# A change to a kernel

A Trainium2 kernel in raw Bass for eight cores. Each change is traced through the code before it is run; then its result is given, and at the end why.

## The inputs

From the reference program:

~~~python
kernel_name = 'mk_prb_d1_jaxref_1024_598236'
def setup_inputs(seed: int = 0):
    np.random.seed(seed)
    _w = jnp.asarray
    def _L0_attn_setup():
        import jax, jax.numpy as jnp
        import numpy as np
        D = 1024
        key = jax.random.key(seed)
        ks = jax.random.split(key, 7)
        s = D ** (-0.5)
        return {'x': jax.random.normal(ks[0], (8, 2048, D), dtype=jnp.float32), 'Wq': jax.random.normal(ks[1], (D, D), dtype=jnp.float32) * s, 'bq': jax.random.normal(ks[2], (D,), dtype=jnp.float32) * 0.01, 'Wk': jax.random.normal(ks[3], (D, D), dtype=jnp.float32) * s, 'bk': jax.random.normal(ks[4], (D,), dtype=jnp.float32) * 0.01, 'Wv': jax.random.normal(ks[5], (D, D), dtype=jnp.float32) * s, 'bv': jax.random.normal(ks[6], (D,), dtype=jnp.float32) * 0.01}
    _L0_attn_in = _L0_attn_setup()
    def _L0_ffn_setup():
        import jax, jax.numpy as jnp
        import numpy as np
        B, S, H, E = (2, 8192, 1024, 8)
        SCALE = 0.5
        key = jax.random.key(seed)
        k1, k2 = jax.random.split(key)
        x = jax.random.normal(k1, (B, S, H), dtype=jnp.float32)
        gate_w = jax.random.normal(k2, (E, H), dtype=jnp.float32) * 0.02
        coeff = SCALE * (1.0 + 0.05 * jnp.arange(E, dtype=jnp.float32))
        expert_w = coeff[:, None, None] * jnp.eye(H, dtype=jnp.float32)
        return {'x': x, 'gate_w': gate_w, 'expert_w': expert_w}
    _L0_ffn_in = _L0_ffn_setup()
    _d = {
        "L0_attn_x": _L0_attn_in["x"],
        "L0_attn_Wq": _L0_attn_in["Wq"],
        "L0_attn_bq": _L0_attn_in["bq"],
        "L0_attn_Wk": _L0_attn_in["Wk"],
        "L0_attn_bk": _L0_attn_in["bk"],
        "L0_attn_Wv": _L0_attn_in["Wv"],
        "L0_attn_bv": _L0_attn_in["bv"],
        "L0_ffn_gate_w": _L0_ffn_in["gate_w"],
        "L0_ffn_expert_w": _L0_ffn_in["expert_w"],
    }
    _x0 = _d["L0_attn_x"]
    _d["L0_attn_x"] = jax.random.normal(jax.random.fold_in(jax.random.key(seed), 1), (8, 4096, 1024), dtype=_x0.dtype)
    del _x0
    return _d
~~~

## The kernel

This version passes the check below. Parts that the changes do not touch are left out, as marked.

~~~python
import contextlib
import numpy as np
import ml_dtypes
import concourse.bass as bass
import concourse.mybir as mybir
from concourse.bass_utils import run_bass_kernel_spmd
F32 = mybir.dt.float32
BF16 = mybir.dt.bfloat16
U32 = mybir.dt.uint32
U8 = mybir.dt.uint8
Act = mybir.ActivationFunctionType
Alu = mybir.AluOpType
AX = mybir.AxisListType.X
S = 4096
D = 1024
E = 8
NT = S // 128
NB = S // 256
NP = 16 * NB
LEAD = 20
NX = 39
C0 = 104
R0 = 90
ROUTE_AT = {R0 + s: k for k, s in enumerate((0, 2, 3, 4, 5, 6, 7, 9))}
PRE = 8
G0 = -16
def half(n):
    return 2 * C0 + 1 + 8 * n
def units_before(c):
    if c <= 0:
        return PRE + max(0, c - G0) * 5 // 8
    return min(4 * NT, units_before(0) + c * 5 // 4)
def early(i):
    return i % 2 == 0 and 12 <= i
T_AT = {half(n): n for n in range(NX)}
H0_AT = {half(n) + 2: n for n in range(NX)}
H1_AT = {half(n) + 4: n for n in range(NX)}
BASE_AT = {c + 1: u // 4 for c in range(G0, NP)
           for u in range(units_before(c), units_before(c + 1)) if u % 4 == 3}
BASE_AT[-LEAD] = 1
LAST = max(NP, half(NX - 1) // 2 + 6)
GROUPS = [(i,) for i in range(4)] + [(i, i + 1) for i in range(4, NT, 2)]
STAT_AFTER = {2: 4, 3: 5, 4: 6, 5: 7}
STAT_AFTER.update({i: i // 2 + 5 for i in range(6, NT - 6, 2)})
def sub_step(b, k):
    return 16 * b + (-3, -2, -1)[k] if k < 3 else 16 * b + 2 * k - 5
SUB_AT = {sub_step(b, k): 8 * b + k for b in range(NB) for k in range(8)}
def build_nc():
    nc = bass.Bass("TRN2", target_bir_lowering=False, dynamic_dma_scratch_size=4096)
    def ext(name, shape, dt=F32):
        return nc.dram_tensor(name, shape, dt, kind="ExternalInput").ap()
# ... lines 52 to 56 left out
    gw_h = ext("gwb", [128, E * D])
# ... lines 58 to 66 left out
    out_h = nc.dram_tensor("out", [S + 128, D], F32, kind="ExternalOutput").ap()
    s_Q = nc.dram_tensor("s_Q", [NB, 128, 2048], BF16, kind="Internal").ap()
    s_xnb = nc.dram_tensor("s_xnb", [S + 128, D], BF16, kind="Internal").ap()
    s_W = nc.dram_tensor("s_W", [E * 256, 4096], BF16, kind="Internal").ap()
    base = 4224
    RB = base + 131072
    def at(name, shape, dt, off):
        return nc.alloc_sbuf_tensor_at(name, shape, dt, offset=off)
    V = at("V", [128, NT * D], BF16, base)
    xnT = at("xnT", [128, NT * D], BF16, base + 65536)
# ... lines 77 to 81 left out
    ZB = RB + 61440
# ... lines 83 to 88 left out
    xnb = at("xnb", [128, 4 * D], BF16, RB + 73728)
# ... lines 90 to 92 left out
    px1 = at("px1", [128, 3 * D], F32, RB + 49152)
    G1 = at("G1", [128, 3 * D], F32, ZB)
    G2 = at("G2", [128, 4 * D], F32, ZB + 12288)
    px = at("px", [128, 2 * D], F32, ZB)
    xn2 = at("xn2", [128, 2 * D], BF16, ZB + 8192)
    rc = at("rc_s", [128, 288], F32, ZB)
    tri = at("tri_s", [128, 256], BF16, ZB + 1152)
    mxr = at("mxr", [128, 32], F32, ZB + 1664)
# ... lines 101 to 117 left out
    xg = at("xg", [128, D], BF16, ZB + 16384)
    xgT = at("xgT", [128, D], BF16, ZB + 18432)
    ye = at("ye", [128, 2 * D], F32, ZB + 20480)
    SB = ZB + 28672
    ident = at("ident", [128, 128], F32, SB)
    identb = at("identb", [128, 128], BF16, SB + 512)
    logit = at("logit", [128, 256], F32, SB + 768)
    mv = at("mv", [128, 64], F32, SB + 1792)
    cq = at("cq", [128, 32], F32, SB + 1792)
    nmean = at("nmean", [128, 32], F32, SB + 2048)
    rstd = at("rstd", [128, 32], F32, SB + 2176)
    nmr = at("nmr", [128, 32], F32, SB + 2304)
# ... lines 130 to 133 left out
    vb = at("vb", [128, 9], F32, SB + 2592)
# ... lines 135 to 139 left out
    linv = at("linv", [128, 2], F32, SB + 2816)
# ... lines 141 to 144 left out
    V3 = V[:].rearrange("p (t f) -> p t f", t=NT)
# ... lines 146 to 148 left out
    EPS, ZERO, ONE = cst[:, 0:1], cst[:, 1:2], cst[:, 2:3]
# ... lines 150 to 152 left out
    def slot(j):
        o = 512 * (j % LEAD)
        return ring[:, o:o + 512]
    def ptile(c, t, q):
        o = 1024 * (c % LEAD) + 256 * t + 128 * q
        return ringP[:, o:o + 128]
    with contextlib.ExitStack() as es:
        def sem(name):
            return es.enter_context(nc.semaphore(name))
        pO = [es.enter_context(nc.psum_tensor(f"pO{q}", [128, D], F32)) for q in range(2)]
        pS = es.enter_context(nc.psum_tensor("pS", [128, D], F32))
        pM = es.enter_context(nc.psum_tensor("pM", [128, 512], F32))
        pE = es.enter_context(nc.psum_tensor("pE", [128, 512], F32))
        pMb = pM[:].bitcast(BF16)
        pEb = pE[:].bitcast(BF16)
# ... lines 168 to 177 left out
        a_rstd = sem("a_rstd")
        p_nmr = sem("p_nmr")
        a_xnb = sem("a_xnb")
        a_xn2 = sem("a_xn2")
        st_xnb = [sem(f"st_xnb{p}") for p in range(2)]
        t_tp = sem("t_tp")
        a_xnT = sem("a_xnT")
        t_V = sem("t_V")
        v_V = sem("v_V")
        t_u = sem("t_u")
# ... lines 188 to 191 left out
        t_M = sem("t_M")
        a_M = sem("a_M")
        t_vb = sem("t_vb")
        v_vb = sem("v_vb")
        t_Q = sem("t_Q")
        a_Q = sem("a_Q")
        st_Q = [sem(f"st_Q{p}") for p in range(2)]
# ... lines 199 to 201 left out
        ld_g2 = sem("ld_g2")
        ld_g7 = sem("ld_g7")
        v_g2 = sem("v_g2")
        ld_rx = [sem(f"ld_rx{p}") for p in range(2)]
        v_rd = sem("v_rd")
        p_rs1 = sem("p_rs1")
        a_base = sem("a_base")
        st_base = [sem(f"st_base{p}") for p in range(2)]
        ld_Qb = [sem(f"ld_Qb{p}") for p in range(2)]
        t_S = sem("t_S")
        a_S = sem("a_S")
# ... lines 213 to 217 left out
        v_sub = sem("v_sub")
        a_P = sem("a_P")
        t_PV = sem("t_PV")
        p_add = sem("p_add")
        p_sum = sem("p_sum")
        p_fold = sem("p_fold")
        t_l = sem("t_l")
        v_l = sem("v_l")
        a_O = sem("a_O")
        st_out = sem("st_out")
# ... lines 228 to 238 left out
        t_H = sem("t_H")
        a_y = sem("a_y")
        st_y = [sem(f"st_y{p}") for p in range(2)]
        blk = es.enter_context(nc.Block("main"))
        @blk.sync
        def _(sy):
            def load_x(i):
                p = i % 6
                sy.dma_start(xin[:, p * D:(p + 1) * D],
                             x_h[i * 128:(i + 1) * 128, :]).then_inc(ld_x[p], 16)
            def g_row(e):
                return gw_h[:, e * D:(e + 1) * D]
            load_x(0)
# ... lines 252 to 262 left out
            def x_used(i):
                sy.wait_ge(a_xnb, i + 1)
                if early(i):
                    sy.wait_ge(v_x, (i - 12) // 2 + 1)
            for i in range(NT - 6):
                x_used(i)
                load_x(i + 6)
                if i == 3:
                    sy.dma_start(gx[:], g_row(1)).then_inc(ld_gx, 16)
                    sy.dma_start(g0x[:], g_row(0)).then_inc(ld_gx, 16)
            def load_px(i):
                p = (i + 2) % 3
                if i >= 3:
                    sy.wait_ge(v_pd, i - 2)
                sy.dma_start(px1[:, p * D:(p + 1) * D],
                             x_h[i * 128:(i + 1) * 128, :]).then_inc(ld_px[p], 16)
            for i in (26, 27, 28, 29):
                x_used(i)
            load_px(0)
            for k, e in ((2, 0), (0, 2), (1, 3)):
                sy.dma_start(G1[:, k * D:(k + 1) * D], g_row(e)).then_inc(ld_g1, 16)
            x_used(30)
            load_px(1)
            x_used(31)
            for i in range(2, NT):
                load_px(i)
                if i == 5:
                    sy.wait_ge(t_tp, NT)
                    sy.wait_ge(v_V, NT)
                    for k in range(3):
                        sy.dma_start(G2[:, k * D:(k + 1) * D],
                                     g_row(4 + k)).then_inc(ld_g2, 16)
            sy.dma_start(s_xnb[S:S + 128, :], zb_h).then_inc(ld_z, 16)
            sy.dma_start(out_h[S:S + 128, :], zf_h).then_inc(ld_z, 16)
            def load_rx(i):
                p = i % 2
                if i >= 2:
                    sy.wait_ge(st_base[p], 16 * (i // 2))
                sy.dma_start(px[:, p * D:(p + 1) * D],
                             x_h[i * 128:(i + 1) * 128, :]).then_inc(ld_rx[p], 16)
            sy.wait_ge(v_pd, NT)
            sy.dma_start(G2[:, 3 * D:4 * D], g_row(7)).then_inc(ld_g7, 16)
            load_rx(0)
            load_rx(1)
            for i in range(NT):
                p = i % 2
                sy.wait_ge(a_base, i + 1)
                sy.dma_start(out_h[i * 128:(i + 1) * 128, :],
                             px[:, p * D:(p + 1) * D]).then_inc(st_base[p], 16)
                sy.dma_start(s_xnb[i * 128:(i + 1) * 128, :],
                             xn2[:, p * D:(p + 1) * D]).then_inc(st_xnb[p], 16)
                if i + 2 < NT:
                    load_rx(i + 2)
            for p in range(2):
                sy.wait_ge(st_base[p], 16 * 16)
                sy.wait_ge(st_xnb[p], 16 * 16)
            sy.dma_start(rc[:], rc_h).then_inc(ld_rc, 16)
            sy.dma_start(tri[:], tri_h).then_inc(ld_rc, 16)
            sy.wait_ge(ld_z, 32)
        @blk.gpsimd
        def _(g):
            def load_wqk(n):
                wt, wh = (Wq, wq_h) if n < 8 else (Wk, wk_h)
                k = n % 8
                g.dma_start(wt[:, k * D:(k + 1) * D],
                            wh[k * 128:(k + 1) * 128, :]).then_inc(ld_wqk, 16)
            g.wait_ge(ld_x[0], 16)
            for k in range(8):
                g.dma_start(Wv[:, k * D:(k + 1) * D],
                            wv_h[k * 128:(k + 1) * 128, :]).then_inc(ld_wv[k], 16)
            for k, ts in enumerate(GROUPS):
                g.wait_ge(a_rstd, k + 1)
                cs = slice(ts[0], ts[-1] + 1)
                g.tensor_tensor(nmr[:, cs], nmean[:, cs], rstd[:, cs],
                                op=Alu.mult).then_inc(p_nmr, 1)
                if k >= 5:
                    load_wqk(k - 5)
# ... lines 340 to 343 left out
            g.tensor_scalar(rs1[:], rstd[:], 1.0, 1.0, op0=Alu.mult,
                            op1=Alu.add).then_inc(p_rs1, 1)
            def cast_w(n):
                r = slice(64 * n, 64 * n + 64)
                g.dma_start(s_W[r, :].rearrange("r (k f) -> (r k) f", f=D),
                            ew_h[r, :].rearrange("r (k f) -> (r k) f", f=D)
                            ).then_inc(cw, 16)
            adds = 0
            def psum(G):
# ... lines 353 to 360 left out
                else:
                    g.wait_ge(p_sum, G)
                    g.tensor_tensor(acc[:], acc[:], P0, op=Alu.add).then_inc(p_add, 1)
                    adds += 1
                    g.wait_ge(p_add, adds)
                    g.tensor_tensor(acc[:], acc[:], P1, op=Alu.add).then_inc(p_sum, 1)
                if G % 8 == 7:
                    g.wait_ge(p_sum, G + 1)
                    g.tensor_tensor(acc[:, 0:256], acc[:, 0:256], acc[:, 256:512],
                                    op=Alu.add).then_inc(p_fold, 1)
            added = 0
            scattered = 0
            def all_scattered():
                if scattered >= 1:
                    g.wait_ge(st_y[0], 16 * ((scattered + 1) // 2))
                if scattered >= 2:
                    g.wait_ge(st_y[1], 16 * (scattered // 2))
            def add_out(b, q):
                i = 2 * b + q
                g.wait_ge(a_O, i + 1)
                g.dma_start(out_h[i * 128:(i + 1) * 128, :], stag[:, q * D:(q + 1) * D],
                            accum_op=Alu.add).then_inc(st_out, 16)
            def gather_w(n, h):
                if n >= 1:
                    g.wait_ge(t_H, 2 * (n - 1) + h + 1)
                g.indirect_dma_start(
                    We[:, h * 4096:(h + 1) * 4096], None,
                    s_W, bass.IndirectOffsetOnAxis(widx[:, 2 * n + h:2 * n + h + 1], 0)
                ).then_inc(ld_w[h], 16)
            def gather_x(n):
                if n >= 1:
                    g.wait_ge(t_xT, n)
                g.indirect_dma_start(
                    xg[:], None, s_xnb, bass.IndirectOffsetOnAxis(perm[:, n:n + 1], 0)
                ).then_inc(ld_xg, 16)
            def scatter_y(n):
                g.wait_ge(a_y, 2 * n + 2)
                g.wait_ge(st_out, 16 * added)
                all_scattered()
                g.indirect_dma_start(
                    out_h, bass.IndirectOffsetOnAxis(perm[:, n:n + 1], 0),
                    ye[:, (n % 2) * D:(n % 2 + 1) * D], None,
                    compute_op=Alu.add).then_inc(st_y[n % 2], 16)
            for c in range(-LEAD, LAST + 1):
                G = (c + 3) // 2
                if c % 2 == 1 and 0 <= G < 8 * NB and G % 8 > 1:
                    psum(G)
# ... lines 408 to 413 left out
                    cast_w(n)
                if c == R0 + 10:
                    g.wait_ge(v_perm, 1)
                    for p in range(2):
                        g.wait_ge(st_xnb[p], 16 * 16)
                    g.wait_ge(ld_z, 32)
                    gather_x(0)
                    g.wait_ge(v_perm, 2)
                    g.wait_ge(cw, 16 * 32)
                    gather_w(0, 0)
                    gather_w(0, 1)
                    for p in range(2):
                        g.wait_ge(st_base[p], 16 * 16)
                for h in (2 * c - 1, 2 * c):
                    if h in T_AT and T_AT[h] + 1 < NX:
                        gather_x(T_AT[h] + 1)
                    if h in H0_AT and H0_AT[h] + 1 < NX:
                        gather_w(H0_AT[h] + 1, 0)
                    if h in H1_AT and H1_AT[h] + 1 < NX:
                        gather_w(H1_AT[h] + 1, 1)
                for h in (2 * c - 2, 2 * c - 1):
                    if h in H1_AT:
                        scatter_y(H1_AT[h])
                        scattered += 1
                if c % 16 == 0 and 16 <= c <= NP:
                    b = c // 16 - 1
                    for p in range(2):
                        g.wait_ge(st_base[p], 16 * (b + 1))
                    all_scattered()
                    add_out(b, 0)
                    add_out(b, 1)
                    added += 2
            g.wait_ge(st_out, 32 * NB)
            g.wait_ge(st_y[0], 16 * 20)
            g.wait_ge(st_y[1], 16 * 19)
        @blk.vector
        def _(v):
# ... lines 451 to 453 left out
            v.memset(logit[:], 0.0)
            def stat(k):
                ts = GROUPS[k]
                for i in ts:
                    p = i % 6
                    v.wait_ge(ld_x[p], 16 * (i // 6 + 1))
                    if i >= 4:
                        v.drain()
                    for h in range(2):
                        o = (i % 4) * 12 + 6 * h
                        v.bn_stats(st6[:, o:o + 6],
                                   xin[:, p * D + h * 512:p * D + (h + 1) * 512])
                v.drain()
                for i in ts:
                    o = (i % 4) * 12
                    v.bn_aggr(mv[:, 2 * i:2 * i + 2], st6[:, o:o + 12])
                v.drain()
                a, b = ts[0], ts[-1] + 1
                mvk = mv[:, 2 * a:2 * b].rearrange("p (i m) -> p i m", m=2)
                v.tensor_scalar(nmean[:, a:b], mvk[:, :, 0], -1.0, None,
                                op0=Alu.mult).then_inc(v_stat, 1)
            def unit(xt, row, i, out):
                v.drain()
                v.scalar_tensor_tensor(dump[:], xt, nmean[:, i:i + 1], row,
                                       op0=Alu.add, op1=Alu.mult, accum_out=out)
            def pass1(i):
                p = (i + 2) % 3
                v.wait_ge(ld_px[p], 16 * (i // 3 + 1))
                xt = px1[:, p * D:(p + 1) * D]
                if not early(i):
                    unit(xt, gx[:], i, logit[:, 8 * i + 1:8 * i + 2])
                unit(xt, G1[:, 0:D], i, logit[:, 8 * i + 2:8 * i + 3])
                unit(xt, G1[:, D:2 * D], i, logit[:, 8 * i + 3:8 * i + 4])
                v.drain()
                v.sem_inc(v_pd, 1)
            for k in range(4):
                stat(k)
            v.wait_ge(ld_bv, 16)
            pV = [pO[0], pO[1], pS]
            for i in range(NT):
                v.wait_ge(t_V, i + 1)
                v.tensor_tensor(V[:, i * D:(i + 1) * D], pV[i % 3][:], bvb[:],
                                op=Alu.add).then_inc(v_V, 1)
                if i in STAT_AFTER:
                    stat(STAT_AFTER[i])
                if i == 6:
                    v.wait_ge(ld_gx, 32)
                    v.tensor_tensor(gx[:], gx[:], g0x[:], op=Alu.subtract).then_inc(v_gx, 1)
                if i == 8:
# ... lines 503 to 517 left out
                    pass1(0)
            for i in range(1, NT):
                pass1(i)
                if i == 9:
                    v.wait_ge(t_vb, 1)
                    v.tensor_copy(vb[:], pM[:, 0:9])
                    v.drain()
                    v.tensor_scalar(cq[:], pM[:, 16:48], vb[:, 8:9], None,
                                    op0=Alu.add).then_inc(v_vb, 1)
            v.wait_ge(ld_g2, 48)
            for k in range(4):
                if k == 3:
                    v.wait_ge(ld_g7, 16)
                op = v.tensor_tensor(G2[:, k * D:(k + 1) * D], G2[:, k * D:(k + 1) * D],
                                     G1[:, 2 * D:3 * D], op=Alu.subtract)
            op.then_inc(v_g2, 1)
            def unit2(u):
                i, r = divmod(u, 4)
                p = i % 2
                if r == 0:
                    v.wait_ge(ld_rx[p], 16 * (i // 2 + 1))
                unit(px[:, p * D:(p + 1) * D], G2[:, r * D:(r + 1) * D], i,
                     logit[:, 8 * i + 4 + r:8 * i + 5 + r])
                if r == 3:
                    v.drain()
                    v.sem_inc(v_rd, 1)
# ... lines 544 to 561 left out
            def rowmax(b):
                v.wait_ge(t_mT, b + 1)
                v.tensor_reduce(mx[:], pM[:, 0:256].rearrange("p (q k) -> p q k", q=2),
                                axis=AX, op=Alu.max)
                v.drain()
                v.tensor_tensor(mx[:], mx[:], cq[:, 2 * b:2 * b + 2], op=Alu.add)
                v.drain()
                v.tensor_tensor(mx[:], mx[:], cq[:, 2 * b:2 * b + 2],
                                op=Alu.subtract).then_inc(v_mx, 1)
            def sub(G):
                if G % 8 == 0:
                    v.wait_ge(t_mB, G // 8 + 1)
                o = 512 * ((2 * G) % LEAD)
                s4 = ring[:, o:o + 1024].rearrange("p (t q) -> p t q", t=4)
                v.tensor_tensor(s4, s4, pM[:, 256:512].unsqueeze(1).to_broadcast([128, 4, 256]),
                                op=Alu.subtract).then_inc(v_sub, 1)
# ... lines 578 to 592 left out
            def mid(ap, n):
                return ap.unsqueeze(1).to_broadcast([128, n, ap.shape[1]])
            def last(ap, n):
                return ap.unsqueeze(2).to_broadcast([128, ap.shape[1], n])
# ... lines 597 to 681 left out
            for c in range(-LEAD, LAST + 1):
                if c % 16 == 14 and 0 <= c < NP:
                    v.wait_ge(t_l, c // 16 + 1)
                    v.reciprocal(linv[:], pM[:, 0:2]).then_inc(v_l, 1)
                first = c in SUB_AT and SUB_AT[c] % 8 == 0
                if c in SUB_AT and not first:
# ... lines 688 to 695 left out
                    unit2(u)
                if c in ROUTE_AT:
                    route(ROUTE_AT[c])
        @blk.scalar
        def _(a):
            a.wait_ge(v_cst, 1)
            a.activation(lnv[:, 0:1], EPS, Act.Ln, bias=EPS, scale=1.0)
            def small(k):
                b, e = GROUPS[k][0], GROUPS[k][-1] + 1
                a.wait_ge(v_stat, k + 1)
                mvk = mv[:, 2 * b:2 * e].rearrange("p (i m) -> p i m", m=2)
                a.drain()
                a.activation(lnv[:, 0:e - b], mvk[:, :, 1], Act.Ln, bias=EPS, scale=1.0)
                a.drain()
                a.activation(rstd[:, b:e], lnv[:, 0:e - b], Act.Exp, bias=ZERO,
                             scale=-0.5).then_inc(a_rstd, 1)
            def norm(i):
                if i < 4:
                    a.wait_ge(p_nmr, i + 1)
                elif i % 2 == 0:
                    a.wait_ge(p_nmr, i // 2 + 3)
                if i >= 4:
                    a.wait_ge(t_tp, i - 3)
                a.activation(xnb[:, (i % 4) * D:(i % 4 + 1) * D],
                             xin[:, (i % 6) * D:(i % 6 + 1) * D], Act.Identity,
                             bias=nmr[:, i:i + 1], scale=rstd[:, i:i + 1]
                             ).then_inc(a_xnb, 1)
            tpb = [pMb, pEb]
            def keep(i):
                a.wait_ge(t_tp, i + 1)
                a.copy(xnT[:, i * D:(i + 1) * D], tpb[i % 2][:]).then_inc(a_xnT, 1)
            small(0)
            norm(0)
            small(1)
            norm(1)
            keep(0)
            small(2)
            norm(2)
            keep(1)
            small(3)
            norm(3)
            keep(2)
            keep(3)
            small(4)
            norm(4)
            norm(5)
# ... lines 742 to 752 left out
            a.wait_ge(t_u, 1)
            a.copy(ub[:], pM[:, 48:56]).then_inc(a_u, 1)
            pX = [pO[0], pO[1], pS]
            for c in range(8):
                a.wait_ge(t_M, c + 1)
                a.copy(Mt[:, c * D:(c + 1) * D], pX[c % 3][:]).then_inc(a_M, 1)
            bank = [pO[0][:, 0:512], pO[0][:, 512:D], pO[1][:, 0:512], pO[1][:, 512:D],
                    pS[:, 0:512], pS[:, 512:D]]
            a.wait_ge(p_rs1, 1)
            def base(i):
                p = i % 2
                a.wait_ge(v_rd, i + 1)
                if i >= 2:
                    a.wait_ge(st_xnb[p], 16 * (i // 2))
                xp = px[:, p * D:(p + 1) * D]
                a.activation(xn2[:, p * D:(p + 1) * D], xp, Act.Identity,
                             bias=nmr[:, i:i + 1], scale=rstd[:, i:i + 1]
                             ).then_inc(a_xn2, 1)
                a.wait_ge(a_xn2, i + 1)
                a.activation(xp, xp, Act.Identity, bias=nmr[:, i:i + 1],
                             scale=rs1[:, i:i + 1]).then_inc(a_base, 1)
            a.wait_ge(v_vb, 1)
            for k in range(64):
                gq, j = divmod(k, 8)
                a.wait_ge(t_Q, k + 1)
# ... lines 778 to 784 left out
                a.activation(dst, bank[k % 6].rearrange("p (a q) -> p a q", a=2),
                             Act.Identity, bias=vb[:, j:j + 1], scale=1.0).then_inc(a_Q, 1)
                if j == 7 and gq >= 1:
                    a.wait_ge(a_Q, k + 1)
# ... lines 789 to 794 left out
            def evict_x(n):
                a.wait_ge(t_xT, n + 1)
                if n >= 1:
                    a.wait_ge(t_H, 2 * n)
                a.copy(xgT[:], pEb[:]).then_inc(a_xT, 1)
            def evict_y(n, h):
                a.wait_ge(t_H, 2 * n + h + 1)
                if n >= 2 and h == 0:
                    a.wait_ge(st_y[n % 2], 16 * (n // 2))
                o = (n % 2) * D + h * 512
                a.copy(ye[:, o:o + 512], pE[:]).then_inc(a_y, 1)
            def evict_job(h):
                if h in T_AT:
                    evict_x(T_AT[h])
                if h in H0_AT:
                    evict_y(H0_AT[h], 0)
                if h in H1_AT:
                    evict_y(H1_AT[h], 1)
            for c in range(-LEAD, LAST + 1):
                if c % 16 == 15 and 0 <= c < NP:
                    b = c // 16
                    a.wait_ge(v_l, b + 1)
                    a.wait_ge(t_PV, c + 1)
                    if b >= 1:
                        a.wait_ge(st_out, 32 * b)
                    for q in range(2):
                        a.activation(stag[:, q * D:(q + 1) * D], pO[q][:], Act.Copy,
                                     bias=0.0, scale=linv[:, q:q + 1]).then_inc(a_O, 1)
                evict_job(2 * c)
                j = c + LEAD
                if j < NP:
# ... lines 826 to 828 left out
                    if j == 8:
                        a.wait_ge(st_Q[1], 32 * 4)
                        a.wait_ge(st_Q[0], 32 * 3)
                    a.copy(slot(j), pS[:, (j % 2) * 512:(j % 2 + 1) * 512]).then_inc(a_S, 1)
                    if j % 16 == 15 and j // 16 + 2 < NB:
                        b = j // 16 + 2
                        a.dma_start(Qb[:, (b % 2) * 2048:(b % 2 + 1) * 2048],
                                    s_Q[b]).then_inc(ld_Qb[b % 2], 16)
                if c - 1 in SUB_AT:
                    G = SUB_AT[c - 1]
# ... lines 839 to 843 left out
                    a.activation(dst, src, Act.Exp, bias=ZERO,
                                 scale=1.0 / 32.0).then_inc(a_P, 1)
                evict_job(2 * c + 1)
                if c in BASE_AT:
                    base(BASE_AT[c])
        @blk.tensor
        def _(t):
            t.wait_ge(ld_id, 16)
            tpb = [pMb, pEb]
            def turn(i):
                t.wait_ge(a_xnb, i + 1)
                if i >= 2:
                    t.wait_ge(a_xnT, i - 1)
                for dc in range(8):
                    tr = t.transpose(tpb[i % 2][:, dc * 128:(dc + 1) * 128],
                                     xnb[:, (i % 4) * D + dc * 128:
                                         (i % 4) * D + (dc + 1) * 128], identb[:])
                tr.then_inc(t_tp, 1)
            pX = [pO[0], pO[1], pS]
            def vmm(i, dc):
                for h in range(2):
                    mm = t.matmul(pX[i % 3][:, h * 512:(h + 1) * 512], xnT4[:, i, dc, :],
                                  Wv[:, dc * D + h * 512:dc * D + (h + 1) * 512],
                                  start=(dc == 0), stop=(dc == 7))
                return mm
            for i in range(4):
                turn(i)
            t.wait_ge(a_xnT, 3)
            for dc in range(8):
                t.wait_ge(ld_wv[dc], 16)
                for i in range(3):
                    mm = vmm(i, dc)
                    if dc == 7:
                        mm.then_inc(t_V, 1)
            for i in range(3, NT):
                if i + 1 < NT:
                    turn(i + 1)
                t.wait_ge(a_xnT, i + 1)
                t.wait_ge(v_V, i - 2)
                for dc in range(8):
                    mm = vmm(i, dc)
                mm.then_inc(t_V, 1)
            t.wait_ge(ld_wqk, 256)
            t.wait_ge(v_pre, 1)
            for j in range(8):
                for ec in range(8):
                    mm = t.matmul(pM[:, 48 + j:49 + j],
                                  Wq[:, ec * D + j * 128:ec * D + (j + 1) * 128],
                                  bkb[:, ec:ec + 1], start=(ec == 0), stop=(ec == 7))
            mm.then_inc(t_u, 1)
            for c in range(8):
                if c < 3:
                    t.wait_ge(v_V, (NT - 1, NT, NT - 2)[c])
                else:
                    t.wait_ge(a_M, c - 2)
                for h in range(2):
                    for ec in range(8):
                        mm = t.matmul(pX[c % 3][:, h * 512:(h + 1) * 512],
                                      Wq[:, ec * D + c * 128:ec * D + (c + 1) * 128],
                                      Wk[:, ec * D + h * 512:ec * D + (h + 1) * 512],
                                      start=(ec == 0), stop=(ec == 7))
                mm.then_inc(t_M, 1)
            t.wait_ge(a_u, 1)
            for j in range(8):
# ... lines 908 to 930 left out
            def scores(j):
# ... lines 932 to 938 left out
                for kt in range(2):
                    o = (j % 2) * 512 + kt * 256
                    for dc in range(8):
                        mm = t.matmul(pS[:, o:o + 256], xnT4[:, 2 * k + kt, dc, :],
                                      Qb4[:, b % 2, dc, :], start=(dc == 0), stop=(dc == 7))
                mm.then_inc(t_S, 1)
            def pv(c):
                b, k = divmod(c, 16)
                if k % 2 == 0:
                    t.wait_ge(a_P, c // 2 + 1)
                if k == 0:
                    t.wait_ge(a_O, 2 * b - 1) if b else t.wait_ge(a_Q, 64)
                for kt in range(2):
                    for q in range(2):
                        if k + kt == 0 and q == 1 and b:
                            t.wait_ge(a_O, 2 * b)
                        for h in range(2):
                            mm = t.matmul(pO[q][:, h * 512:(h + 1) * 512], ptile(c, kt, q),
                                          V3[:, 2 * k + kt, h * 512:(h + 1) * 512],
                                          start=(k + kt == 0), stop=(k == 15 and kt == 1))
                mm.then_inc(t_PV, 1)
            def turn_xg(n):
                t.wait_ge(ld_xg, 16 * (n + 1))
                t.wait_ge(a_y, 2 * n) if n else t.wait_ge(v_perm, 1)
                for dc in range(8):
                    tr = t.transpose(pEb[:, dc * 128:(dc + 1) * 128],
                                     xg[:, dc * 128:(dc + 1) * 128], identb[:])
                tr.then_inc(t_xT, 1)
            def expert(n, h):
                t.wait_ge(ld_w[h], 16 * (n + 1))
                t.wait_ge(a_xT, n + 1) if h == 0 else t.wait_ge(a_y, 2 * n + 1)
                for dc in range(8):
                    mm = t.matmul(pE[:], xgT[:, dc * 128:(dc + 1) * 128],
                                  We[:, h * 4096 + dc * 512:h * 4096 + (dc + 1) * 512],
                                  start=(dc == 0), stop=(dc == 7))
                mm.then_inc(t_H, 1)
            def job(h):
                if h in T_AT:
                    turn_xg(T_AT[h])
                if h in H0_AT:
                    expert(H0_AT[h], 0)
                if h in H1_AT:
                    expert(H1_AT[h], 1)
            for c in range(-LEAD, LAST + 1):
# ... lines 983 to 988 left out
                if (c + 4) % 16 == 0 and 0 <= b < NB:
                    t.wait_ge(v_fold, b + 1)
                    if b == 0:
                        t.wait_ge(v_vb, 1)
                    else:
                        t.wait_ge(v_sub, 8 * b)
                    if b >= 2:
# ... lines 996 to 1031 left out
    def arr(n):
        return np.asarray(inputs[n], f32)
# ... lines 1034 to 1066 left out
_NC_CACHE = {}
# ... lines 1068 to 1080 left out
    if S not in _NC_CACHE:
# ... lines 1082 to 1086 left out
~~~

## The check

Each version is built for the chip and then run in the instruction-level simulator with its race detector on. The run must end, and the outputs must be finite and agree with the reference within bounds. A version can fail by a data race, a semaphore race, a deadlock, NaN or inf, wrong values, a read of memory that it has not written, or a refusal by the build. The simulator fills memory that was never written with NaN and refuses most reads of bytes that still belong to an earlier tile.

## Change 1, to the kernel above

~~~diff
--- before.py
+++ after.py
@@ -23,9 +23,9 @@
 R0 = 90
 ROUTE_AT = {R0 + s: k for k, s in enumerate((0, 2, 3, 4, 5, 6, 7, 9))}
 PRE = 8
-G0 = -16
+G0 = -LEAD
 def half(n):
-    return 2 * C0 + 1 + 8 * n
+    return 2 * C0 + 1 + 29 * n // 4
 def units_before(c):
     if c <= 0:
         return PRE + max(0, c - G0) * 5 // 8
@@ -40,7 +40,7 @@
 BASE_AT[-LEAD] = 1
 LAST = max(NP, half(NX - 1) // 2 + 6)
 GROUPS = [(i,) for i in range(4)] + [(i, i + 1) for i in range(4, NT, 2)]
-STAT_AFTER = {2: 4, 3: 5, 4: 6, 5: 7}
+STAT_AFTER = {2: 5, 3: 6, 4: 7}
 STAT_AFTER.update({i: i // 2 + 5 for i in range(6, NT - 6, 2)})
 def sub_step(b, k):
     return 16 * b + (-3, -2, -1)[k] if k < 3 else 16 * b + 2 * k - 5
@@ -93,8 +93,7 @@
     px1 = at("px1", [128, 3 * D], F32, RB + 49152)
     G1 = at("G1", [128, 3 * D], F32, ZB)
     G2 = at("G2", [128, 4 * D], F32, ZB + 12288)
-    px = at("px", [128, 2 * D], F32, ZB)
-    xn2 = at("xn2", [128, 2 * D], BF16, ZB + 8192)
+    px = at("px", [128, 3 * D], F32, ZB)
     rc = at("rc_s", [128, 288], F32, ZB)
     tri = at("tri_s", [128, 256], BF16, ZB + 1152)
     mxr = at("mxr", [128, 32], F32, ZB + 1664)
@@ -118,6 +117,7 @@
     xg = at("xg", [128, D], BF16, ZB + 16384)
     xgT = at("xgT", [128, D], BF16, ZB + 18432)
     ye = at("ye", [128, 2 * D], F32, ZB + 20480)
+    fin = at("fin", [128, 2 * D], F32, ZB)
     SB = ZB + 28672
     ident = at("ident", [128, 128], F32, SB)
     identb = at("identb", [128, 128], BF16, SB + 512)
@@ -178,9 +178,9 @@
         a_rstd = sem("a_rstd")
         p_nmr = sem("p_nmr")
         a_xnb = sem("a_xnb")
-        a_xn2 = sem("a_xn2")
-        st_xnb = [sem(f"st_xnb{p}") for p in range(2)]
+        st_xnb = [sem(f"st_xnb{p}") for p in range(4)]
         t_tp = sem("t_tp")
+        v_xnT = sem("v_xnT")
         a_xnT = sem("a_xnT")
         t_V = sem("t_V")
         v_V = sem("v_V")
@@ -192,7 +192,8 @@
         t_M = sem("t_M")
         a_M = sem("a_M")
         t_vb = sem("t_vb")
-        v_vb = sem("v_vb")
+        a_vb = sem("a_vb")
+        a_cq = sem("a_cq")
         t_Q = sem("t_Q")
         a_Q = sem("a_Q")
         st_Q = [sem(f"st_Q{p}") for p in range(2)]
@@ -202,11 +203,11 @@
         ld_g2 = sem("ld_g2")
         ld_g7 = sem("ld_g7")
         v_g2 = sem("v_g2")
-        ld_rx = [sem(f"ld_rx{p}") for p in range(2)]
+        ld_rx = [sem(f"ld_rx{p}") for p in range(3)]
         v_rd = sem("v_rd")
         p_rs1 = sem("p_rs1")
         a_base = sem("a_base")
-        st_base = [sem(f"st_base{p}") for p in range(2)]
+        st_base = [sem(f"st_base{p}") for p in range(3)]
         ld_Qb = [sem(f"ld_Qb{p}") for p in range(2)]
         t_S = sem("t_S")
         a_S = sem("a_S")
@@ -218,6 +219,10 @@
         v_sub = sem("v_sub")
         a_P = sem("a_P")
         t_PV = sem("t_PV")
+        t_last = sem("t_last")
+        ld_fin = sem("ld_fin")
+        v_fin = sem("v_fin")
+        st_fin = sem("st_fin")
         p_add = sem("p_add")
         p_sum = sem("p_sum")
         p_fold = sem("p_fold")
@@ -264,10 +269,15 @@
                 sy.wait_ge(a_xnb, i + 1)
                 if early(i):
                     sy.wait_ge(v_x, (i - 12) // 2 + 1)
+            def store_xn(i):
+                p = i % 4
+                sy.dma_start(s_xnb[i * 128:(i + 1) * 128, :],
+                             xnb[:, p * D:(p + 1) * D]).then_inc(st_xnb[p], 16)
             for i in range(NT - 6):
                 x_used(i)
                 load_x(i + 6)
-                if i == 3:
+                store_xn(i)
+                if i == 5:
                     sy.dma_start(gx[:], g_row(1)).then_inc(ld_gx, 16)
                     sy.dma_start(g0x[:], g_row(0)).then_inc(ld_gx, 16)
             def load_px(i):
@@ -278,47 +288,54 @@
                              x_h[i * 128:(i + 1) * 128, :]).then_inc(ld_px[p], 16)
             for i in (26, 27, 28, 29):
                 x_used(i)
+                store_xn(i)
             load_px(0)
             for k, e in ((2, 0), (0, 2), (1, 3)):
                 sy.dma_start(G1[:, k * D:(k + 1) * D], g_row(e)).then_inc(ld_g1, 16)
             x_used(30)
             load_px(1)
+            store_xn(30)
             x_used(31)
+            store_xn(31)
             for i in range(2, NT):
                 load_px(i)
-                if i == 5:
-                    sy.wait_ge(t_tp, NT)
-                    sy.wait_ge(v_V, NT)
-                    for k in range(3):
-                        sy.dma_start(G2[:, k * D:(k + 1) * D],
-                                     g_row(4 + k)).then_inc(ld_g2, 16)
             sy.dma_start(s_xnb[S:S + 128, :], zb_h).then_inc(ld_z, 16)
             sy.dma_start(out_h[S:S + 128, :], zf_h).then_inc(ld_z, 16)
             def load_rx(i):
-                p = i % 2
-                if i >= 2:
-                    sy.wait_ge(st_base[p], 16 * (i // 2))
+                p = i % 3
+                if i >= 3:
+                    sy.wait_ge(st_base[p], 16 * (i // 3))
                 sy.dma_start(px[:, p * D:(p + 1) * D],
                              x_h[i * 128:(i + 1) * 128, :]).then_inc(ld_rx[p], 16)
             sy.wait_ge(v_pd, NT)
             sy.dma_start(G2[:, 3 * D:4 * D], g_row(7)).then_inc(ld_g7, 16)
             load_rx(0)
             load_rx(1)
+            sy.wait_ge(v_g2, 1)
+            load_rx(2)
             for i in range(NT):
-                p = i % 2
+                p = i % 3
                 sy.wait_ge(a_base, i + 1)
                 sy.dma_start(out_h[i * 128:(i + 1) * 128, :],
                              px[:, p * D:(p + 1) * D]).then_inc(st_base[p], 16)
-                sy.dma_start(s_xnb[i * 128:(i + 1) * 128, :],
-                             xn2[:, p * D:(p + 1) * D]).then_inc(st_xnb[p], 16)
-                if i + 2 < NT:
-                    load_rx(i + 2)
-            for p in range(2):
-                sy.wait_ge(st_base[p], 16 * 16)
-                sy.wait_ge(st_xnb[p], 16 * 16)
+                if i + 3 < NT:
+                    load_rx(i + 3)
+            for p in range(3):
+                sy.wait_ge(st_base[p], 16 * ((NT + 2 - p) // 3))
             sy.dma_start(rc[:], rc_h).then_inc(ld_rc, 16)
             sy.dma_start(tri[:], tri_h).then_inc(ld_rc, 16)
             sy.wait_ge(ld_z, 32)
+            sy.wait_ge(t_H, 2 * NX)
+            for p in range(2):
+                sy.wait_ge(st_y[p], 16 * ((NX + 1 - p) // 2))
+            for q in range(2):
+                sy.dma_start(fin[:, q * D:(q + 1) * D],
+                             out_h[S - 256 + q * 128:S - 128 + q * 128, :]).then_inc(ld_fin, 16)
+            for q in range(2):
+                sy.wait_ge(v_fin, q + 1)
+                sy.dma_start(out_h[S - 256 + q * 128:S - 128 + q * 128, :],
+                             fin[:, q * D:(q + 1) * D]).then_inc(st_fin, 16)
+            sy.wait_ge(st_fin, 32)
         @blk.gpsimd
         def _(g):
             def load_wqk(n):
@@ -331,6 +348,8 @@
                 g.dma_start(Wv[:, k * D:(k + 1) * D],
                             wv_h[k * 128:(k + 1) * 128, :]).then_inc(ld_wv[k], 16)
             for k, ts in enumerate(GROUPS):
+                if k < 4:
+                    continue
                 g.wait_ge(a_rstd, k + 1)
                 cs = slice(ts[0], ts[-1] + 1)
                 g.tensor_tensor(nmr[:, cs], nmean[:, cs], rstd[:, cs],
@@ -378,6 +397,7 @@
             def add_out(b, q):
                 i = 2 * b + q
                 g.wait_ge(a_O, i + 1)
+                g.wait_ge(st_base[i % 3], 16 * (i // 3 + 1))
                 g.dma_start(out_h[i * 128:(i + 1) * 128, :], stag[:, q * D:(q + 1) * D],
                             accum_op=Alu.add).then_inc(st_out, 16)
             def gather_w(n, h):
@@ -401,6 +421,7 @@
                     out_h, bass.IndirectOffsetOnAxis(perm[:, n:n + 1], 0),
                     ye[:, (n % 2) * D:(n % 2 + 1) * D], None,
                     compute_op=Alu.add).then_inc(st_y[n % 2], 16)
+            pending = []
             for c in range(-LEAD, LAST + 1):
                 G = (c + 3) // 2
                 if c % 2 == 1 and 0 <= G < 8 * NB and G % 8 > 1:
@@ -414,36 +435,38 @@
                     cast_w(n)
                 if c == R0 + 10:
                     g.wait_ge(v_perm, 1)
-                    for p in range(2):
-                        g.wait_ge(st_xnb[p], 16 * 16)
+                    for p in range(4):
+                        g.wait_ge(st_xnb[p], 16 * 8)
                     g.wait_ge(ld_z, 32)
                     gather_x(0)
                     g.wait_ge(v_perm, 2)
                     g.wait_ge(cw, 16 * 32)
                     gather_w(0, 0)
                     gather_w(0, 1)
-                    for p in range(2):
-                        g.wait_ge(st_base[p], 16 * 16)
+                    for p in range(3):
+                        g.wait_ge(st_base[p], 16 * ((NT + 2 - p) // 3))
+                if c % 16 == 0 and 16 <= c < NP:
+                    pending.append(c // 16 - 1)
+                due = pending and not C0 <= c <= half(NX - 1) // 2
                 for h in (2 * c - 1, 2 * c):
                     if h in T_AT and T_AT[h] + 1 < NX:
                         gather_x(T_AT[h] + 1)
                     if h in H0_AT and H0_AT[h] + 1 < NX:
                         gather_w(H0_AT[h] + 1, 0)
+                        due = pending
                     if h in H1_AT and H1_AT[h] + 1 < NX:
                         gather_w(H1_AT[h] + 1, 1)
+                if due:
+                    b = pending.pop()
+                    all_scattered()
+                    add_out(b, 0)
+                    add_out(b, 1)
+                    added += 2
                 for h in (2 * c - 2, 2 * c - 1):
                     if h in H1_AT:
                         scatter_y(H1_AT[h])
                         scattered += 1
-                if c % 16 == 0 and 16 <= c <= NP:
-                    b = c // 16 - 1
-                    for p in range(2):
-                        g.wait_ge(st_base[p], 16 * (b + 1))
-                    all_scattered()
-                    add_out(b, 0)
-                    add_out(b, 1)
-                    added += 2
-            g.wait_ge(st_out, 32 * NB)
+            g.wait_ge(st_out, 32 * (NB - 1))
             g.wait_ge(st_y[0], 16 * 20)
             g.wait_ge(st_y[1], 16 * 19)
         @blk.vector
@@ -488,6 +511,11 @@
                 v.sem_inc(v_pd, 1)
             for k in range(4):
                 stat(k)
+            for i in range(4):
+                v.wait_ge(t_tp, i + 1)
+                v.tensor_copy(xnT[:, i * D:(i + 1) * D], (pMb, pEb)[i % 2][:]
+                              ).then_inc(v_xnT, 1)
+            stat(4)
             v.wait_ge(ld_bv, 16)
             pV = [pO[0], pO[1], pS]
             for i in range(NT):
@@ -496,7 +524,7 @@
                                 op=Alu.add).then_inc(v_V, 1)
                 if i in STAT_AFTER:
                     stat(STAT_AFTER[i])
-                if i == 6:
+                if i == 7:
                     v.wait_ge(ld_gx, 32)
                     v.tensor_tensor(gx[:], gx[:], g0x[:], op=Alu.subtract).then_inc(v_gx, 1)
                 if i == 8:
@@ -518,12 +546,7 @@
                     pass1(0)
             for i in range(1, NT):
                 pass1(i)
-                if i == 9:
-                    v.wait_ge(t_vb, 1)
-                    v.tensor_copy(vb[:], pM[:, 0:9])
-                    v.drain()
-                    v.tensor_scalar(cq[:], pM[:, 16:48], vb[:, 8:9], None,
-                                    op0=Alu.add).then_inc(v_vb, 1)
+            v.wait_ge(a_cq, 1)
             v.wait_ge(ld_g2, 48)
             for k in range(4):
                 if k == 3:
@@ -533,9 +556,9 @@
             op.then_inc(v_g2, 1)
             def unit2(u):
                 i, r = divmod(u, 4)
-                p = i % 2
+                p = i % 3
                 if r == 0:
-                    v.wait_ge(ld_rx[p], 16 * (i // 2 + 1))
+                    v.wait_ge(ld_rx[p], 16 * (i // 3 + 1))
                 unit(px[:, p * D:(p + 1) * D], G2[:, r * D:(r + 1) * D], i,
                      logit[:, 8 * i + 4 + r:8 * i + 5 + r])
                 if r == 3:
@@ -696,6 +719,13 @@
                     unit2(u)
                 if c in ROUTE_AT:
                     route(ROUTE_AT[c])
+            v.drain()
+            v.wait_ge(ld_fin, 32)
+            for q in range(2):
+                v.wait_ge(t_last, q + 1)
+                v.scalar_tensor_tensor(fin[:, q * D:(q + 1) * D], pO[q][:], linv[:, q:q + 1],
+                                       fin[:, q * D:(q + 1) * D], op0=Alu.mult,
+                                       op1=Alu.add).then_inc(v_fin, 1)
         @blk.scalar
         def _(a):
             a.wait_ge(v_cst, 1)
@@ -711,11 +741,15 @@
                              scale=-0.5).then_inc(a_rstd, 1)
             def norm(i):
                 if i < 4:
-                    a.wait_ge(p_nmr, i + 1)
+                    a.drain()
+                    a.activation(nmr[:, i:i + 1], nmean[:, i:i + 1], Act.Copy, bias=0.0,
+                                 scale=rstd[:, i:i + 1])
+                    a.drain()
                 elif i % 2 == 0:
-                    a.wait_ge(p_nmr, i // 2 + 3)
+                    a.wait_ge(p_nmr, i // 2 - 1)
                 if i >= 4:
                     a.wait_ge(t_tp, i - 3)
+                    a.wait_ge(st_xnb[i % 4], 16 * (i // 4))
                 a.activation(xnb[:, (i % 4) * D:(i % 4 + 1) * D],
                              xin[:, (i % 6) * D:(i % 6 + 1) * D], Act.Identity,
                              bias=nmr[:, i:i + 1], scale=rstd[:, i:i + 1]
@@ -724,18 +758,9 @@
             def keep(i):
                 a.wait_ge(t_tp, i + 1)
                 a.copy(xnT[:, i * D:(i + 1) * D], tpb[i % 2][:]).then_inc(a_xnT, 1)
-            small(0)
-            norm(0)
-            small(1)
-            norm(1)
-            keep(0)
-            small(2)
-            norm(2)
-            keep(1)
-            small(3)
-            norm(3)
-            keep(2)
-            keep(3)
+            for i in range(4):
+                small(i)
+                norm(i)
             small(4)
             norm(4)
             norm(5)
@@ -753,6 +778,12 @@
             a.wait_ge(t_u, 1)
             a.copy(ub[:], pM[:, 48:56]).then_inc(a_u, 1)
             pX = [pO[0], pO[1], pS]
+            a.wait_ge(v_V, NT)
+            for p in range(4):
+                a.wait_ge(st_xnb[p], 16 * 8)
+            for k in range(3):
+                a.dma_start(G2[:, k * D:(k + 1) * D],
+                            gw_h[:, (4 + k) * D:(5 + k) * D]).then_inc(ld_g2, 16)
             for c in range(8):
                 a.wait_ge(t_M, c + 1)
                 a.copy(Mt[:, c * D:(c + 1) * D], pX[c % 3][:]).then_inc(a_M, 1)
@@ -760,18 +791,15 @@
                     pS[:, 0:512], pS[:, 512:D]]
             a.wait_ge(p_rs1, 1)
             def base(i):
-                p = i % 2
                 a.wait_ge(v_rd, i + 1)
-                if i >= 2:
-                    a.wait_ge(st_xnb[p], 16 * (i // 2))
-                xp = px[:, p * D:(p + 1) * D]
-                a.activation(xn2[:, p * D:(p + 1) * D], xp, Act.Identity,
-                             bias=nmr[:, i:i + 1], scale=rstd[:, i:i + 1]
-                             ).then_inc(a_xn2, 1)
-                a.wait_ge(a_xn2, i + 1)
+                xp = px[:, (i % 3) * D:(i % 3 + 1) * D]
                 a.activation(xp, xp, Act.Identity, bias=nmr[:, i:i + 1],
                              scale=rs1[:, i:i + 1]).then_inc(a_base, 1)
-            a.wait_ge(v_vb, 1)
+            a.wait_ge(t_vb, 1)
+            a.copy(vb[:], pM[:, 0:9]).then_inc(a_vb, 1)
+            a.wait_ge(a_vb, 1)
+            a.activation(cq[:], pM[:, 16:48], Act.Identity, bias=vb[:, 8:9],
+                         scale=1.0).then_inc(a_cq, 1)
             for k in range(64):
                 gq, j = divmod(k, 8)
                 a.wait_ge(t_Q, k + 1)
@@ -811,7 +839,7 @@
                 if h in H1_AT:
                     evict_y(H1_AT[h], 1)
             for c in range(-LEAD, LAST + 1):
-                if c % 16 == 15 and 0 <= c < NP:
+                if c % 16 == 15 and 0 <= c < NP - 1:
                     b = c // 16
                     a.wait_ge(v_l, b + 1)
                     a.wait_ge(t_PV, c + 1)
@@ -852,8 +880,10 @@
             tpb = [pMb, pEb]
             def turn(i):
                 t.wait_ge(a_xnb, i + 1)
-                if i >= 2:
-                    t.wait_ge(a_xnT, i - 1)
+                if i >= 6:
+                    t.wait_ge(a_xnT, i - 5)
+                elif i >= 2:
+                    t.wait_ge(v_xnT, i - 1)
                 for dc in range(8):
                     tr = t.transpose(tpb[i % 2][:, dc * 128:(dc + 1) * 128],
                                      xnb[:, (i % 4) * D + dc * 128:
@@ -866,23 +896,27 @@
                                   Wv[:, dc * D + h * 512:dc * D + (h + 1) * 512],
                                   start=(dc == 0), stop=(dc == 7))
                 return mm
-            for i in range(4):
+            for i in range(3):
                 turn(i)
-            t.wait_ge(a_xnT, 3)
+            t.wait_ge(v_xnT, 3)
             for dc in range(8):
                 t.wait_ge(ld_wv[dc], 16)
+                if dc == 4:
+                    turn(3)
                 for i in range(3):
                     mm = vmm(i, dc)
                     if dc == 7:
                         mm.then_inc(t_V, 1)
             for i in range(3, NT):
-                if i + 1 < NT:
+                if 3 < i < NT - 1:
                     turn(i + 1)
-                t.wait_ge(a_xnT, i + 1)
+                t.wait_ge(v_xnT, 4) if i == 3 else t.wait_ge(a_xnT, i - 3)
                 t.wait_ge(v_V, i - 2)
                 for dc in range(8):
                     mm = vmm(i, dc)
                 mm.then_inc(t_V, 1)
+                if i == 3:
+                    turn(4)
             t.wait_ge(ld_wqk, 256)
             t.wait_ge(v_pre, 1)
             for j in range(8):
@@ -948,6 +982,16 @@
                     t.wait_ge(a_P, c // 2 + 1)
                 if k == 0:
                     t.wait_ge(a_O, 2 * b - 1) if b else t.wait_ge(a_Q, 64)
+                if c == NP - 1:
+                    for q in range(2):
+                        for kt in range(2):
+                            for h in range(2):
+                                mm = t.matmul(pO[q][:, h * 512:(h + 1) * 512],
+                                              ptile(c, kt, q),
+                                              V3[:, 2 * k + kt, h * 512:(h + 1) * 512],
+                                              start=False, stop=(kt == 1))
+                        mm.then_inc(t_last, 1)
+                    return
                 for kt in range(2):
                     for q in range(2):
                         if k + kt == 0 and q == 1 and b:
@@ -989,7 +1033,7 @@
                 if (c + 4) % 16 == 0 and 0 <= b < NB:
                     t.wait_ge(v_fold, b + 1)
                     if b == 0:
-                        t.wait_ge(v_vb, 1)
+                        t.wait_ge(a_cq, 1)
                     else:
                         t.wait_ge(v_sub, 8 * b)
                     if b >= 2:
~~~

### Trace

1. Hunks in order.
 - Schedule: `G0 = -LEAD`, `half(n)` at 29/4 half-steps, `STAT_AFTER` starts at group 5.
 - SBUF: `px` grows to three slots, `xn2` goes, `fin` is added at `ZB`.
 - Semaphores: `st_xnb` x4, `ld_rx`/`st_base` x3, `v_xnT`, `a_vb`, `a_cq`, `t_last`, `ld_fin`, `v_fin`, `st_fin`; `a_xn2` and `v_vb` go.
 - sync: `store_xn` from `xnb`, `gx` loads at i == 5, `G2` loads leave, `load_rx` modulo 3, final `fin` load and store.
 - gpsimd: `nmr` skips groups 0-3, `pending` adds, end count 32*(NB-1).
 - vector: copies `xnT` 0-3, `stat(4)` earlier, waits `a_cq`, adds the `fin` tail.
 - scalar: `nmr` 0-3, `st_xnb` wait, three `G2` DMAs, `base` without `xn2`, `vb`/`cq`, last eviction dropped.
 - tensor: turn order, `pv(NP - 1)` split, `a_cq` wait.

2. Start-up: can it stall? Scalar runs small/norm 0-3, each needing only `v_stat` 1..4, which vector gives before its copies. Tensor runs turns 0-2; turn(2) waits `v_xnT` 1. Vector copies 0-2 on `t_tp` 1..3, so `v_xnT` 3 arrives and vmm(0..2) starts. At dc == 4, turn(3) waits `a_xnb` 4 and `v_xnT` 2, both met. It writes `pE`, while the open groups are in `pO` and `pS`, so no accumulation bit is cleared. Vector copy 3 gives `v_xnT` 4, then `stat(4)`. vmm(3) waits `v_xnT` 4 and `v_V` 1. turn(4) waits `v_xnT` 3, turn(5) waits 4, turn(6) waits `a_xnT` 1, meaning keep(4). vmm(4) waits `a_xnT` 1, vmm(31) waits 28, which equals the keeps 4..31. The loop of keeps lies in left-out lines; its count fits if it starts at 4.

3. `nmr` for tiles 0-3: is the scalar read ordered? `a.drain()` stands after the Exp that writes `rstd`, and again between the `nmr` write and its use as bias. `nmean` is covered by `v_stat` in `small`. A Copy with a [128,1] scale is a normal ACTIVATE operand. For norm(4) the count is i//2-1 = 1, the first gpsimd group; norm(6) takes 2; norm(30) takes 14, the last group of 14. The counts match.

4. `xnb` reuse now has a DMA reader. norm(4) waits `st_xnb[0]` 16 and `t_tp` 1; norm(31) waits `st_xnb[3]` 16*7. store_xn(i) follows `x_used(i)`, thus `a_xnb` i+1. Two stores on one semaphore cannot overlap, because norm(i+4) waits for the former one. New dependency: norm(16) needs store_xn(12), which needs `v_x` 1. The early unit is in left-out lines of the vector loop; the printed part does not show its index. The `gx` subtract is at i == 7, reached when turn(8) is done, and its loads wait only for `a_xnb` 6. No printed cycle.

5. `G2` slots 0-2 start at ZB+12288 = RB+73728, exactly `xnb`. The scalar DMAs wait `v_V` NT and all four `st_xnb` 16*8 (32 stores over 4). Transpose reads: turn(31) precedes vmm(30) and vmm(31) on tensor, and the Trainium skill's TensorE page has matmuls complete in program order, so `v_V` 32 covers them. The second half of slot 2's neighbours is unseen. `ld_g2` reaches 48.

6. `px` slot 2 lies at ZB+8192, the bytes of `G1[:, 2D:3D]`, read by all four subtractions. `load_rx(2)` waits `v_g2`, incremented by the fourth. Could subtraction 0-2 still read? The VectorE queue is strict FIFO, and the VectorE page says the next op does not start until the pipe empties; the fourth's completion is later. Slots 0 and 1 wait `v_pd` NT. For reuse, `load_rx(3)` waits `st_base[0]` 16, `load_rx(31)` waits `st_base[1]` 160. Totals (NT+2-p)//3 are 11, 11, 10, matching 32 tiles.

7. Bases: units start at 8; c=0 gives 20, and 128 is reached at c=87, before `R0` = 90. Key -20 stays free, since loop keys start at -19. Tile 4's units need base(1) stored, at scalar step -20. No stall.

8. `vb`/`cq`: scalar waits `t_vb`, copies, waits `a_vb`, writes `cq`. `cq` aliases `mv`; its last readers are scalar itself and vector stats before `v_V` 32, already waited. Tensor's next printed `pM` guard waits `a_cq`, and vector waits it before the main loop. It needs only `t_vb` and earlier, so no cycle is visible.

9. `pending`: is a block left out or late? half(38) = 209+275 = 484, so the window is 104..242. For c = 16..96 the add is immediate. At 112 the block waits for the next H0 key, at most 4 steps off. Scalar needs it at c=127. At c=240, half(37)+2 = 479 = 2c-1 and 38 < NX, so block 14 is added there. That makes 15 blocks, `st_out` 480, the new end count. `pop()` never meets two entries. `due` may be the list itself, evaluated before the pop. Scatter still waits `16 * added`, and add_out follows `all_scattered()`, so accumulations stay apart.

10. Half-steps are now even or odd. Scalar has both `evict_job(2 * c)` and `(2 * c + 1)`; gpsimd pairs cover each h once. The calls to tensor's `job` are left out. Spacing 7 keeps T, H0, H1 in order; `evict_y(n,0)` needs scatter(n-2), about 12 half-steps earlier. The last scatter, h=488, is at c=245, below LAST = 256.

11. Last block. `pv(255)` skips `t_PV`; the largest printed wait is 240 (c=239). `k` = 15 is odd, and pair 254 already waited `a_P` 128. Each q closes with `t_last`. Vector reads `pO[0]` while tensor writes `pO[1]`: separate banks. `linv` is from c=254 on vector, with `v.drain()` after. One PSUM tensor input, one SBUF input, legal. Dropping scalar's eviction leaves `a_O` at 30, and the largest wait is 2*15.

12. `fin` covers ZB..ZB+8192, over `px`, `rc`, `tri` and route scratch. sync waits `t_H` 78, `st_y` 20 and 19, after all `st_base`. Tensor waited for `v_perm` and every gather; scatters have finished reading `perm`. Rows 3840..4095 get no add_out and all scatters have landed. Stores wait `v_fin`, and sync ends on `st_fin` 32. The order closes.

13. Weighing: no printed line fails. The riskiest new access is `load_rx(2)` over `G1`'s third row, closed by `sy.wait_ge(v_g2, 1)`; next is `fin`, closed by the `t_H` and `st_y` waits. What remains is in unseen lines: early units, keeps, job calls. The forecast is a pass, with a hang the main residual.

Verdict before the run: it passes the check (chance of passing: 80 in 100).

### Result

The version passed the check. It also gave the right result on a Trainium2 chip.

## Why change 1 passed

A near version failed with a data race:

~~~text
RaceCondition: Single-core race (core 0)
READ(linv_106) without proper synchronization with prior op WRITE(linv_106) which is DVE instruction #889, but this READ is only synchronized with DVE instructions through #888.
Prior Instruction I-3973 : DVE Reciprocal out=[dt.float32@linv_106_set:[[2, 128], [1, 2]]] in=[dt.float32@pM_set:[[512, 128], [1, 2]]]  update:S[v_l]++1
[cut]
~~~

From that version to this one:

~~~diff
--- before.py
+++ after.py
@@ -720,4 +720,5 @@
                 if c in ROUTE_AT:
                     route(ROUTE_AT[c])
+            v.drain()
             v.wait_ge(ld_fin, 32)
             for q in range(2):
~~~

The place that could most easily have broken is `linv` in the new vector tail. At c = 254 vector runs `v.reciprocal(linv[:], pM[:, 0:2]).then_inc(v_l, 1)`. The last key of `SUB_AT` is 16*15 + 9 = 249, so no later printed vector operation stands between it and the tail, which reads `linv[:, q:q + 1]` as a scalar operand. In the earlier kernel the last `linv` was read by scalar after `a.wait_ge(v_l, b + 1)` with b = 15; `0 <= c < NP - 1` removes that trip, so nothing printed waits for the sixteenth count.

The waits on `ld_fin` and `t_last` count DMAs and matmuls, not the reciprocal. `v.drain()` is what orders the read. The near version lacks only that line, and its message names the write, `DVE Reciprocal` #889, with the read ordered only through #888. The printed part does not name the reading instruction, but the added drain orders only what vector issues after it, and the tail's `scalar_tensor_tensor` is the only printed vector read of `linv`.

The deciding rule is in the Trainium skill's VectorE page and agrees with the message: issue order does not make a same-engine read-after-write safe, and a `[P,1]` operand written by the preceding op was measured stale on trn2. The near version on a chip: not run.

The trace in hindsight. Step 11 decided it for `linv`: "`linv` is from c=254 on vector, with `v.drain()` after", though step 13 ranked `load_rx(2)` and `fin` as riskier.

Step 7 is false in "loop keys start at -19": the first unit with u % 4 == 3 is u = 11, reached at c = -14, so the first loop key is -13; key -20 is still free.

Step 6 is false in "the next op does not start until the pipe empties" as an unconditional rule: the VectorE page adds that an op not held starts earlier.

Steps 2, 4 and 10 rested on left-out keeps, early units and `job` calls; the result shows no stall there in the simulator.

To carry over. When a consumer moves from another engine onto the producer's own engine, as `linv` did here, check that a drain or a wait on the producer's semaphore replaces the cross-engine wait that was dropped.
